# A change to a kernel

A Trainium2 kernel in raw Bass. Each change is traced through the code before it is run; then its result is given, and at the end why.

## The inputs

From the reference program:

~~~python
kernel_name = 'mk_flamingo_gated_d2_seqx_r8_6ca507'
~~~

The reference program's inputs, by name, type and shape:

~~~text
x: float32 [16, 128, 256]
ctx_2048: float32 [16, 128, 256]
mask_BxSx4224_bf0: bool [16, 128, 528]
g_xattn: float32 [2]
g_ffn: float32 [2]
L0_xattn_encoding: float32 [2, 1, 1, 256, 8]
L0_xattn_Wq: float32 [128, 128]
L0_xattn_bq: float32 [128]
L0_xattn_Wk: float32 [128, 128]
L0_xattn_bk: float32 [128]
L0_xattn_Wv: float32 [128, 128]
L0_xattn_bv: float32 [128]
L0_xattn_Wm: float32 [128, 128]
L0_xattn_bm: float32 [128]
L0_ffn_w1: float32 [1024, 256]
L0_ffn_w2: float32 [256, 1024]
L1_xattn_wq: float32 [256, 256]
L1_xattn_wk: float32 [256, 256]
L1_xattn_wv: float32 [256, 256]
L1_xattn_wo: float32 [256, 256]
L1_ffn_gate_w: float32 [8, 256]
L1_ffn_w_gate: float32 [8, 256, 176]
L1_ffn_w_up: float32 [8, 256, 176]
L1_ffn_w_down: float32 [8, 176, 256]
L1_ffn_sw_gate: float32 [256, 704]
L1_ffn_sw_up: float32 [256, 704]
L1_ffn_sw_down: float32 [704, 256]
L1_ffn_shared_gate_w: float32 [256, 1]
~~~

## The kernel

This version passes the check below. Parts that the changes do not touch are left out, as marked.

~~~python
from contextlib import ExitStack
import numpy as np
import concourse.bass as bass
from concourse import mybir
F32 = mybir.dt.float32
BF16 = mybir.dt.bfloat16
F16 = mybir.dt.float16
ALU = mybir.AluOpType
ACT = mybir.ActivationFunctionType
AX = mybir.AxisListType
P = 128
B = 16
D = 256
H, HD = 16, 8
INNER = 1024
E, I, IS = 8, 176, 704
HID = E * I + IS
NCH = -(-HID // P)
NCO = E + 1
GROUP = 4
NG = B // GROUP
EPS = 1e-5
# ... lines 23 to 26 left out
class At:
    def __init__(self, half, odd, rep=None):
        self.half, self.odd = half, odd
        self.rep = 2 * half + odd if rep is None else rep
    def plus(self, k):
        n = self.odd + k
        return At(self.half + n // 2, n % 2, self.rep + k)
    @property
    def b(self):
        return self.half * 2 + self.odd
    def count(self, per, more):
# ... lines 38 to 49 stand in the diff
    ctx = ExitStack()
    with ctx:
        def sb(name, shape, dt=F32):
            return ctx.enter_context(nc.sbuf_tensor(name, shape, dt))
        def sem(name):
            return ctx.enter_context(nc.semaphore(name))
# ... lines 56 to 69 left out
        first = Arena("first_arena", 15360)
        qst = first([2, H, D], BF16)
        kst = first([2, H, D], BF16)
        pT = first([8, 2 * D])
        vst = first([2, 2, H, 32])
# ... lines 75 to 80 stand in the diff
        w1 = second([2, INNER])
        w2 = second([8, D])
        second.at = 0
        wgu_hi = second([2, 2 * HID], F16)
        wgu_lo = second([2, 2 * HID], F16)
        third = Arena("third_arena", 9856)
# ... lines 87 to 92 left out
        third.at = 0
        kTc = third([2, 2, D])
        vc = third([2, 2, D])
        xc = third([2, D])
        xcT = third([2, 2, P])
        qTc = third([2, 2, P])
        pc = third([2, D])
        pcT = third([2, P])
# ... lines 101 to 108 stand in the diff
        self_ = third([NCH * P], rows=3 * NCO)
        sel = third([NCH * P], BF16, rows=3 * NCO)
        cT = third([B * P], BF16, rows=3 * NCO)
# ... lines 112 to 120 left out
        fourth.at = 0
        xT_hi = fourth([2, B * P], F16)
        xT_lo = fourth([2, B * P], F16)
        xd = fourth([2, D])
        xdT = fourth([2, 2, P])
        x_all = sb("x_all", [P, B, D])
        stat = sb("stat", [P, B, 2])
        bnst = sb("bnst", [P, 2, 6])
        agg = sb("agg", [P, 2])
        rstd = sb("rstd", [P, B])
        half_pow = sb("half_pow", [P, 2 * B])
        ident = sb("ident", [P, P])
        identb = sb("identb", [P, P], BF16)
        gates = sb("gates", [P, 4])
        tg = sb("tg", [P, 4])
        pair = [ctx.enter_context(nc.psum_tensor(f"pair{n}", [P, 1024], F32)) for n in range(3)]
        last2 = [ctx.enter_context(nc.psum_tensor(f"bank{n}", [P, 512], F32)) for n in range(6, 8)]
        bank = [pair[n // 2][:, (n % 2) * 512:(n % 2) * 512 + 512] for n in range(6)]
# ... lines 139 to 147 left out
        onesf = sb("onesf", [P, P])
# ... lines 149 to 157 left out
        den = sb("den", [P, B])
        nrm = sb("nrm", [P, 2])
# ... lines 160 to 167 stand in the diff
        cf = sb("cf", [P, B, NCO])
        cfr = sb("cfr", [P, B, NCO])
        cfp = sb("cfp", [P, B, 3, NCO], BF16)
# ... lines 171 to 176 stand in the diff
        s_xiT = sem("x_rounded_turned")
        s_xiTs = sem("x_rounded_turned_stored")
# ... lines 179 to 209 left out
        s_yC = sem("attention_output_done")
        s_xC = sem("x_updated_c")
# ... lines 212 to 218 stand in the diff
        s_xdTs = sem("xdT_stored")
        s_xr = sem("x_scaled")
        s_vb = sem("vector_step_b")
        s_ur = sem("vector_step_routing")
# ... lines 223 to 230 stand in the diff
        s_rta = sem("routing_exp_done")
        s_cT = sem("coefficients_turned")
        s_cTs = sem("coefficients_turned_stored")
        s_g = sem("gate_done")
# ... lines 235 to 241 stand in the diff
        s_x = [sem(f"x_loaded_{g}") for g in range(4)]
# ... lines 243 to 245 left out
        s_pool0 = sem("prepared_by_gpsimd")
# ... lines 247 to 278 left out
        s_apart = {e: sem(f"apart_{n}") for n, e in enumerate(
# ... lines 280 to 284 left out
        s_out = sem("stored")
# ... lines 286 to 292 stand in the diff
        o_scr = nc.dram_tensor("o_scratch", (4, 32, 4 * D), F32).ap()
        psS = pair
        psST = [bank[4], bank[5]]
        psPV = bank[6]
        psM = bank[7]
        psMb = bank[7].bitcast(BF16)
        psXT, psH = bank[7].bitcast(BF16), [pair[0][:, :], pair[1][:, :]]
# ... lines 300 to 307 stand in the diff
            def __call__(self, ins):
# ... lines 309 to 311 left out
            def wait(self):
                self.eng.wait_ge(self.s, self.base + self.n)
        def apart(eng):
            eng.sem_inc(s_apart[eng.engine], 1)
        @block.sync
        def _(sp):
# ... lines 318 to 323 left out
            sp.dma_start(ident[:, :], a["ident"]).then_inc(s_cst, 16)
# ... lines 325 to 374 left out
            def step(at):
                last, nxt, two, three = at.plus(-1), at.plus(1), at.plus(2), at.plus(3)
# ... lines 377 to 394 left out
            load_ctx(At(0, 0))
            sp.wait_ge(s_prep, 1)
            sp.wait_ge(s_pool0, 6)
            step(At(-1, 0))
            step(At(-1, 1))
# ... lines 400 to 411 stand in the diff
                    sp.wait_ge(s_oC, at.count(1, -1))
                sp.dma_start(kTc[:, at.odd, :, 0:P],
                             a["ctxT"][bass.ds(at.b, 1)].rearrange("b (c p) s -> p (b c) s", p=P))\
                  .then_inc(s_kv[at.odd], 16)
                sp.dma_start(vc[:, at.odd, 0, :], a["ctx"][bass.ds(at.b, 1)]
# ... lines 417 to 423 stand in the diff
        @block.gpsimd
        def _(pool):
            ch = Chain(pool, s_pool0)
            ch(nc.gpsimd.memset(half_pow[:, 0:B], -0.5))
            ch(nc.gpsimd.memset(half_pow[:, B:2 * B], 0.5))
# ... lines 429 to 436 left out
            def split(at, w, used, ready, written):
                pool.wait_ge(used, at.count(1, 1))
                if at.rep >= 2:
                    pool.wait_ge(written[at.odd], at.half * 32)
                base = at.count(8, 4 * w)
                def done(ins, k):
# ... lines 443 to 471 left out
            nc.gpsimd.tensor_tensor(rstd[:, :], rstd[:, :], half_pow[:, 0:B], ALU.pow)\
              .then_inc(s_pool0, 1)
            pool.wait_ge(s_b0, PB_NORM)
            nc.gpsimd.tensor_tensor(tb[:, 3, :], tb[:, 3, :], half_pow[:, B:2 * B], ALU.pow)\
              .then_inc(s_pool0, 1)
            def norm_b(at):
# ... lines 478 to 480 left out
                nc.gpsimd.tensor_tensor(nrm[:, at.odd:at.odd + 1], ssq[:, at.odd:at.odd + 1],
                                        half_pow[:, B:B + 1], ALU.pow).then_inc(s_nr, 1)
            steps(pool, norm_b, 0, B, 2, 2)
# ... lines 484 to 492 stand in the diff
            nc.scalar.activation(tg[:, :], gates[:, :], ACT.Tanh).then_inc(s_act0, 1)
            def exp(at, h):
# ... lines 495 to 497 left out
                nc.scalar.activation(pT[:, h % 8, :], psST[h % 2][:, :], ACT.Exp,
                                     scale=float(HD) ** -0.5).then_inc(s_exp, 1)
            def store_o(at, pair):
# ... lines 501 to 503 left out
                nc.scalar.activation(o_sb[:, 2 * pair:2 * pair + 2, :],
                                     psPV[:, :].rearrange("p (g n) -> p g n", g=2),
                                     ACT.Copy).then_inc(s_oe, 1)
            def store_max(at, hf):
                act.wait_ge(s_mt, at.count(2, hf + 1))
                if at.rep >= 1:
                    last = at.plus(-1)
                    act.wait_ge(s_mx[last.odd][hf], last.half * 16 + 16)
                nc.scalar.activation(nmT[:, hf, :], psMb[0:16, 0:D], ACT.Copy).then_inc(s_me, 1)
# ... lines 513 to 523 left out
            def step(at):
                nxt, last = at.plus(1), at.plus(-1)
# ... lines 526 to 557 left out
            def gelu(at):
# ... lines 559 to 561 left out
                nc.scalar.activation(h1[:, :], psH[at.odd], ACT.Gelu,
                                     scale=tb[:, 6, bass.ds(at.b, 1)]).then_inc(s_g1, 1)
# ... lines 564 to 574 left out
            def store_hT(at):
# ... lines 576 to 578 left out
                nc.scalar.activation(hT[:, at.odd, :, :], psHT.rearrange("p (c s) -> p c s", c=8),
                                     ACT.Copy, bias=-ROUND).then_inc(s_hTs, 1)
            def act_b(at):
                last, nxt, two = at.plus(-1), at.plus(1), at.plus(2)
# ... lines 583 to 586 left out
                if last.real():
                    store_hT(last)
# ... lines 589 to 591 left out
            act_b(At(-1, 0))
# ... lines 593 to 600 stand in the diff
                        act.wait_ge(s_oC, nxt.count(1, -1))
                    nc.scalar.activation(vc[:, nxt.odd, 1, :], psV[:, 0:D], ACT.Copy)\
                      .then_inc(s_vCs, 1)
                if at.real():
# ... lines 605 to 607 left out
                    nc.scalar.activation(pcT[:, :, :],
                                         psTp[:, 0:D].rearrange("p (c s) -> p c s", c=2),
                                         ACT.Copy).then_inc(s_pTs, 1)
                if two.real():
                    act.wait_ge(s_xcT, two.count(1, 1))
                    if two.rep >= 2:
                        act.wait_ge(s_vC, two.count(1, -1))
                    nc.scalar.activation(xcT[:, two.odd, :, :],
                                         psTx[:, 0:D].rearrange("p (c s) -> p c s", c=2),
                                         ACT.Copy).then_inc(s_xcTs, 1)
                if at.real():
# ... lines 619 to 621 left out
                    nc.scalar.activation(oTc[:, :, :],
                                         psO[:, 0:D].rearrange("p (c s) -> p c s", c=2),
                                         ACT.Copy).then_inc(s_oCs, 1)
                if nxt.real():
                    act.wait_ge(s_mC, nxt.count(1, 1))
                    if nxt.rep >= 2:
                        act.wait_ge(s_pT, nxt.count(1, -1))
# ... lines 629 to 673 stand in the diff
            pe.wait_ge(s_prep, 3)
# ... lines 675 to 683 left out
            def project_k(at):
                pe.wait_ge(s_ctx[at.odd], at.half * 16 + 16)
# ... lines 686 to 744 left out
            def step(at):
                last, nxt, two, three = at.plus(-1), at.plus(1), at.plus(2), at.plus(3)
                old = at.plus(-2)
# ... lines 748 to 808 left out
            def turn_x(at):
                pe.wait_ge(s_xi, at.count(1, 1))
                if at.rep >= 1:
                    pe.wait_ge(s_xiTs, at.count(1, 0))
                for c in range(2):
                    ins = nc.tensor.transpose(psXT[:, c * P:c * P + P],
                                              xi[:, at.odd, c * P:c * P + P], identb[:, :])
                ins.then_inc(s_xiT, 1)
# ... lines 817 to 843 left out
            def step_b(at):
                last, old, two = at.plus(-1), at.plus(-2), at.plus(2)
# ... lines 846 to 849 left out
                if last.real():
                    turn_h(last)
                if two.real():
                    hidden(two)
            step_b(At(-1, 0))
# ... lines 855 to 863 stand in the diff
                        pe.wait_ge(s_qkCs, nxt.count(1, 0))
# ... lines 865 to 872 left out
                if last.real():
                    pe.wait_ge(s_oCs, last.count(1, 1))
                    if last.rep >= 1:
                        pe.wait_ge(s_xC, last.count(1, 0))
# ... lines 877 to 895 left out
                if two.real():
                    pe.wait_ge(s_xc, two.count(1, 1))
                    if two.rep >= 1:
                        pe.wait_ge(s_xcTs, two.count(1, 0))
# ... lines 900 to 903 left out
                if nxt.real():
                    pe.wait_ge(s_qkCs, nxt.count(1, 1))
                    pe.wait_ge(s_kv[nxt.odd], nxt.half * 32 + 32)
# ... lines 907 to 912 left out
                if at.real():
# ... lines 914 to 916 left out
                    for e in range(2):
                        for c in range(2):
                            ins = nc.tensor.matmul(psO[:, e * P:e * P + P],
# ... lines 920 to 1000 stand in the diff
            dve.wait_ge(s_dve, 1)
            nc.vector.memset(kst[MAXROW:MAXROW + 2, :, :, :], 1.0).then_inc(s_prep, 1)
            for b in range(B):
                if b % 4 == 0:
                    dve.wait_ge(s_x[b // 4], 16)
                nc.vector.bn_stats(bnst[:, b % 2, :], x_all[:, b, :]).then_inc(s_dve, 1)
                dve.wait_ge(s_dve, 2 + 2 * b)
                nc.vector.bn_aggr(stat[:, b, :], bnst[:, b % 2, :]).then_inc(s_dve, 1)
# ... lines 1009 to 1019 left out
            nc.vector.scalar_tensor_tensor(tgbm[:, :], smallA[:, 5:6], tg[:, 0:1], psM[:, 0:1],
                                           ALU.mult, ALU.add).then_inc(s_prep, 1)
# ... lines 1022 to 1029 left out
            def rotate(at, w, made, used, ready):
# ... lines 1031 to 1033 left out
                for i in range(2):
                    ins = nc.vector.scalar_tensor_tensor(
# ... lines 1036 to 1061 left out
            def update(at):
                dve.wait_ge(s_wm, at.count(1, 1))
                xb = x_all[:, bass.ds(at.b, 1), :].rearrange("p b d -> p (b d)")
# ... lines 1065 to 1080 left out
            def step(at):
                old, nxt, two, three = at.plus(-2), at.plus(1), at.plus(2), at.plus(3)
# ... lines 1083 to 1161 left out
            def xb(at):
                return x_all[:, bass.ds(at.b, 1), :].rearrange("p b d -> p (b d)")
# ... lines 1164 to 1192 left out
            def step_b(at):
                old, three = at.plus(-2), at.plus(3)
# ... lines 1195 to 1197 left out
                def scale(k, make):
# ... lines 1199 to 1204 left out
                scale(1, lambda: nc.vector.tensor_reduce(col(0), h2[:, at.odd, :], AX.X, ALU.max,
                                                         apply_absolute_value=True))
# ... lines 1207 to 1248 left out
            ts(rstd[:, :], var, EPS, None, ALU.add).then_inc(s_c0, 1)
            dve.wait_ge(s_pool0, 10)
            def normal_c(at):
                if at.rep >= 2:
                    dve.wait_ge(s_xcT, at.count(1, -1))
                ts(xc[:, at.odd, :], xb(at), stat[:, bass.ds(at.b, 1), 0],
# ... lines 1255 to 1260 stand in the diff
                        dve.wait_ge(s_sC, nxt.count(1, -1))
# ... lines 1262 to 1266 left out
                if last.real():
                    dve.wait_ge(s_yC, last.count(1, 1))
                    dve.wait_ge(s_rC, last.count(1, 1))
                    nc.vector.scalar_tensor_tensor(xb(last), psYC[:, 0:D], smc[:, last.odd, 3:4],
                                                   xb(last), ALU.mult, ALU.add).then_inc(s_xC, 1)
# ... lines 1272 to 1277 left out
                if at.real():
                    dve.wait_ge(s_r0, at.count(1, 1))
                    if at.rep >= 2:
                        dve.wait_ge(s_xC, at.count(1, -1))
                    ts(smc[:, at.odd, 3:4], smc[:, at.odd, 2:3], tg[:, 1:2], None, ALU.mult)\
                        .then_inc(s_rC, 1)
                if three.real():
# ... lines 1285 to 1341 stand in the diff
            u(nc.vector.tensor_reduce(den[:, :], l8, AX.X, ALU.max))
            u.wait()
            wide = lambda t: t.unsqueeze(2).to_broadcast([P, B, E])
            tt(rk[:, 0, :, :], l8, wide(den[:, :]), ALU.subtract).then_inc(s_rt, 1)
# ... lines 1346 to 1376 left out
            u(nc.vector.tensor_copy(cfp[:, :, 0, :], cf[:, :, :]))
            u.wait()
            u(tt(cfr[:, :, :], cf[:, :, :], cfp[:, :, 0, :], ALU.subtract))
            u.wait()
# ... lines 1381 to 1404 stand in the diff
    swap = np.array([(d ^ 1) * H + hf * 8 + h for hf in range(2) for d in range(HD) for h in range(8)])
# ... lines 1406 to 1415 left out
    flat = lambda w: w.transpose(1, 0, 2).reshape(D, E * I)
    wgu = np.concatenate([flat(f("L1_ffn_w_gate")), f("L1_ffn_sw_gate"),
                          flat(f("L1_ffn_w_up")), f("L1_ffn_sw_up")], 1)
    wd = np.zeros((NCH * P, D), np.float32)
    wd[:HID] = np.concatenate([f("L1_ffn_w_down").reshape(E * I, D), f("L1_ffn_sw_down")], 0)
    expert = np.minimum(np.arange(NCH * P) // I, E)
    sel = np.tile(np.arange(NCO)[:, None] == expert[None, :], (3, 1)).astype(np.float32)
# ... lines 1423 to 1448 left out
~~~

## The check

Each version is built for the chip and then run in the instruction-level simulator with its race detector on. The run must end, and the outputs must be finite and agree with the reference within bounds. A version can fail by a data race, a semaphore race, a deadlock, NaN or inf, wrong values, a read of memory that it has not written, or a refusal by the build. The simulator fills memory that was never written with NaN and refuses most reads of bytes that still belong to an earlier tile.

## Change 1, to the kernel above

~~~diff
--- before.py
+++ after.py
@@ -38,12 +38,16 @@
         return self.half * (2 * per) + (self.odd * per + more)
     def real(self):
         return 0 <= self.rep < B
-def steps(eng, body, first, last, lead, tail):
+def steps(eng, body, first, last, lead, tail, cut=None, between=None):
     for n in range(first, lead):
         body(At(n // 2, n % 2))
-    with eng.Fori(lead // 2, (B - tail) // 2) as half:
-        body(At(half, 0, lead))
-        body(At(half, 1, lead + 1))
+    marks = [lead] + [cut] * (cut is not None) + [B - tail]
+    for k in range(len(marks) - 1):
+        if k:
+            between()
+        with eng.Fori(marks[k] // 2, marks[k + 1] // 2) as half:
+            body(At(half, 0, marks[k]))
+            body(At(half, 1, marks[k] + 1))
     for n in range(B - tail, last):
         body(At(n // 2, n % 2))
 def build(nc, a, out):
@@ -75,6 +79,10 @@
         o_sb = first([4, D])
         first.at = 0
         wgu = first([2, 2 * HID])
+        first.at = 0
+        wd_hi = first([NCH, D], F16)
+        wd_lo = first([NCH, D], F16)
+        first.at = 2 * 2 * HID
         wd = first([NCH, D])
         wC = first([4, 2, D])
         second = Arena("second_arena", 2 * 2 * HID)
@@ -101,8 +109,9 @@
         oTc = third([2, P])
         third.at = 0
         gs = third([2, 512])
-        hu = third([2, 512])
-        hd = third([3, 512])
+        hu = third([3, 512])
+        hd_hi = third([2, 512], F16)
+        hd_lo = third([2, 512], F16)
         third.at = 0
         cmp_ = third([2, B * E * E])
         third.at = 9 * 512
@@ -160,8 +169,12 @@
         tq = sb("tq", [P, 2, 8])
         smc = sb("smc", [P, 2, 4])
         wr = sb("wr", [P, 2, NCO])
+        wmp = sb("wmp", [P, 2, 8])
         wmax = sb("wmax", [P, 2])
-        wmaxr = sb("wmaxr", [1, P])
+        wmaxr = sb("wmaxr", [1, 2])
+        wsc = sb("wsc", [P, 8])
+        vard = sb("vard", [P, 2])
+        rstdd = sb("rstdd", [P, 2])
         lg = sb("lg", [P, B, NCO])
         rk = sb("rk", [P, 4, B, E])
         tri = sb("tri", [P, 2, E * E])
@@ -171,6 +184,7 @@
         s_wB = sem("ffn_weights_loaded")
         s_wC = sem("attention_weights_loaded")
         s_wD = sem("expert_weights_loaded")
+        s_wS = sem("sel_loaded")
         s_b0 = sem("prepared_b")
         s_b1 = sem("prepared_b_scalar")
         s_xi = sem("x_rounded")
@@ -212,7 +226,6 @@
         s_bnC = sem("bn_stats_done_c")
         s_stC = sem("stats_ready_c")
         s_d0 = sem("prepared_d")
-        s_d1 = sem("prepared_d_scalar")
         s_dP = sem("prepared_d_tensor")
         s_xd = sem("xd_ready")
         s_xdT = sem("xd_turned")
@@ -223,8 +236,17 @@
         s_ws = sem("weights_summed")
         s_c1 = sem("max_found_c")
         s_r0 = sem("sum_inverted_step")
+        s_vd = sem("variance_ready_d")
+        s_rsd = sem("rstd_ready_d")
+        s_wmp = sem("weight_maxima_of_pieces")
+        s_whi = sem("weights_high_parts")
+        s_wlo = sem("weights_low_parts")
+        s_sel = sem("sel_ready")
         s_xhi = sem("xT_hi_stored")
         s_xlo = sem("xT_lo_stored")
+        s_hu = sem("up_taken")
+        s_hh = sem("hidden_high_part")
+        s_hl = sem("hidden_low_part")
         s_lg = sem("logits_done")
         s_lgs = sem("logits_stored")
         s_rt = sem("routing_step")
@@ -235,7 +257,6 @@
         s_u = sem("up_done")
         s_c = sem("coefficients_spread")
         s_si = sem("silu_done")
-        s_t = sem("gate_times_up")
         s_hd = sem("hidden_ready_d")
         s_dn = sem("down_done")
         s_yD = sem("outputs_ready")
@@ -286,7 +307,7 @@
         block = ctx.enter_context(nc.Block())
         CONST_DMAS = 6
         PB_RSTD, PB_NORM, PB_DONE = 1, 2, 3
-        PD_WMAX, PD_DONE = 5, 6
+        PD_COMBINED, PD_ROW, PD_SCALES = 1, 2, 6
         RT_DONE = 2
         q_scr = [nc.dram_tensor(f"q_scratch_{u}", (2, NPART * HD, 8 * D), BF16).ap() for u in range(2)]
         k_scr = [nc.dram_tensor(f"k_scratch_{u}", (2, NPART * HD, 8 * D), BF16).ap() for u in range(2)]
@@ -300,8 +321,21 @@
         psHT = pair[2][:, :]
         psYB = bank[6]
         psTx, psTp, psQK, psV, psO, psSc, psYC = bank[0:7]
-        psTd, psLg = bank[4:6], bank[6:8]
+        psTd = bank[7]
+        psWm = bank[7]
         psG, psU, psC, acc = bank[4:6], bank[6:8], bank[0:2], pair[1][:, :]
+        GU_PIECE, DN_PIECE = 2 * 2 * HID // 8, NCH * D // 8
+        def rows_of(c):
+            return min(P, HID - (c % NCH) * P)
+        def slot(c):
+            return c % NCH % 2
+        def hu_slot(c):
+            return 2 if c % NCH == NCH - 1 else c % NCH % 2
+        def exists(g, c):
+            return c >= 0 or not (isinstance(g, int) and g == 0)
+        def wait_slot(eng, s_used, g, c):
+            if exists(g, c - 2):
+                eng.wait_ge(s_used, g * NCH + max(c - 1, min(c, 0)))
         class Chain:
             def __init__(self, eng, s):
                 self.eng, self.s, self.n, self.base = eng, s, 0, 0
@@ -400,12 +434,12 @@
             steps(sp, step, 0, B + 1, 4, 4)
             sp.wait_ge(s_xA, B)
             sp.dma_start(wC[:, :, :, :], a["wC"]).then_inc(s_wC, 16)
+            sp.dma_start(wr[:, :, :], a["wr"]).then_inc(s_wC, 16)
             sp.dma_start(wgu[:, :, :], a["wgu"]).then_inc(s_wD, 16)
             sp.dma_start(wd[:, :, :], a["wd"]).then_inc(s_wD, 16)
-            sp.dma_start(wr[:, :, :], a["wr"]).then_inc(s_wD, 16)
             sp.dma_start(tri[:, :, :], a["tri"].partition_broadcast(P)).then_inc(s_wD, 16)
             sp.wait_ge(s_xB, B)
-            sp.dma_start(self_, a["sel"]).then_inc(s_wD, 16)
+            sp.dma_start(self_, a["sel"]).then_inc(s_wS, 16)
             def load_keys(at):
                 if at.rep >= 2:
                     sp.wait_ge(s_sC, at.count(1, -1))
@@ -417,7 +451,7 @@
                              .rearrange("b s d -> (b s) d")).then_inc(s_kv[at.odd], 16)
             steps(sp, load_keys, 0, B, 2, 2)
             for g in range(NG):
-                sp.wait_ge(s_yD, g + 2)
+                sp.wait_ge(s_yD, g + 1)
                 sp.dma_start(out[GROUP * g:GROUP * g + GROUP].rearrange("b s d -> s b d"),
                              x_all[:, GROUP * g:GROUP * g + GROUP, :]).then_inc(s_out, 16)
             sp.wait_ge(s_out, 16 * NG)
@@ -484,9 +518,15 @@
             pool.wait_ge(s_c0, 1)
             nc.gpsimd.tensor_tensor(rstd[:, :], rstd[:, :], half_pow[:, 0:B], ALU.pow)\
               .then_inc(s_pool0, 1)
-            pool.wait_ge(s_d0, 1)
-            nc.gpsimd.tensor_tensor(rstd[:, :], rstd[:, :], half_pow[:, 0:B], ALU.pow)\
-              .then_inc(s_pool0, 1)
+            pool.wait_ge(s_wS, 16)
+            nc.gpsimd.tensor_copy(sel, self_).then_inc(s_sel, 1)
+            def rstd_d(at):
+                pool.wait_ge(s_vd, at.count(1, 1))
+                if at.rep >= 2:
+                    pool.wait_ge(s_xd, at.count(1, -1))
+                nc.gpsimd.tensor_tensor(rstdd[:, at.odd:at.odd + 1], vard[:, at.odd:at.odd + 1],
+                                        half_pow[:, 0:1], ALU.pow).then_inc(s_rsd, 1)
+            steps(pool, rstd_d, 0, B, 2, 2)
         @block.scalar
         def _(act):
             act.wait_ge(s_cst, 16 * CONST_DMAS)
@@ -593,8 +633,17 @@
             act_b(At(-1, 1))
             steps(act, act_b, 0, B + 1, 4, 4)
             act.wait_ge(s_xB, B)
+            flat = lambda t: t.rearrange("p a b -> p (a b)")
+            def high_part(n, at, src, dst, size, scale):
+                cols = bass.ds(at.count(size, -n * size), size)
+                nc.scalar.activation(flat(dst)[:, cols], flat(src)[:, cols], ACT.Copy,
+                                     scale=scale).then_inc(s_whi, 1)
             def act_c(at):
-                nxt, two = at.plus(1), at.plus(2)
+                nxt, two, old, older = at.plus(1), at.plus(2), at.plus(-2), at.plus(-3)
+                if older.real():
+                    act.wait_ge(s_lg, older.count(1, 1))
+                    nc.scalar.activation(lg[:, bass.ds(older.b, 1), :].rearrange("p b e -> p (b e)"),
+                                         psTd[:, D:D + NCO], ACT.Copy).then_inc(s_lgs, 1)
                 if nxt.real():
                     act.wait_ge(s_vC, nxt.count(1, 1))
                     if nxt.rep >= 2:
@@ -629,45 +678,54 @@
                     nc.scalar.activation(pc[:, nxt.odd, :], psSc[:, 0:D], ACT.Exp,
                                          bias=smc[:, nxt.odd, 0:1], scale=float(D) ** -0.5,
                                          accum_out=smc[:, nxt.odd, 1:2]).then_inc(s_eC, 1)
+                if old.real():
+                    act.wait_ge(s_xdT, old.count(1, 1))
+                    turned = psTd[:, 0:D].rearrange("p (c s) -> p c s", c=2)
+                    nc.scalar.activation(xT_hi[:, :, bass.ds(old.b * P, P)], turned, ACT.Copy)
+                    if old.rep >= 2:
+                        act.wait_ge(s_xlo, old.count(1, -1))
+                        act.wait_ge(s_lg, old.count(1, -1))
+                    nc.scalar.activation(xdT[:, old.odd, :, :], turned, ACT.Copy)\
+                      .then_inc(s_xdTs, 1)
+                if 8 <= at.rep < 12:
+                    high_part(8, at, wgu, wgu_hi, 2 * GU_PIECE, wsc[:, 2:3])
+                elif 12 <= at.rep < 16:
+                    if at.rep == 12:
+                        act.wait_ge(s_wlo, 4)
+                    high_part(12, at, wd, wd_hi, 2 * DN_PIECE, wsc[:, 3:4])
             act_c(At(-1, 0))
             act_c(At(-1, 1))
-            steps(act, act_c, 0, B, 2, 2)
-            act.wait_ge(s_xC, B)
-            act.wait_ge(s_d0, PD_WMAX)
-            nc.scalar.activation(wgu_hi[:, :, :], wgu[:, :, :], ACT.Copy, scale=wmax[:, 1:2])\
-              .then_inc(s_d1, 1)
-            def act_route(at):
-                act.wait_ge(s_xdT, at.count(1, 1))
-                for c in range(2):
-                    ins = nc.scalar.activation(xT_hi[:, c, bass.ds(at.b * P, P)],
-                                               psTd[at.odd][:, c * P:c * P + P], ACT.Copy)
-                ins.then_inc(s_xhi, 1)
-                if at.rep >= 2:
-                    act.wait_ge(s_xlo, at.count(1, -1))
-                    act.wait_ge(s_lg, at.count(1, -1))
-                nc.scalar.activation(xdT[:, at.odd, :, :],
-                                     psTd[at.odd][:, 0:D].rearrange("p (c s) -> p c s", c=2),
-                                     ACT.Copy).then_inc(s_xdTs, 1)
-                act.wait_ge(s_lg, at.count(1, 1))
-                nc.scalar.activation(lg[:, bass.ds(at.b, 1), :].rearrange("p b e -> p (b e)"),
-                                     psLg[at.odd][:, 0:NCO], ACT.Copy).then_inc(s_lgs, 1)
-            steps(act, act_route, 0, B, 2, 2)
+            steps(act, act_c, 0, B + 3, 4, 4, 8, lambda: act.wait_ge(s_d0, PD_SCALES))
             act.wait_ge(s_rt, 1)
             nc.scalar.activation(rk[:, 0, :, :], rk[:, 0, :, :], ACT.Exp).then_inc(s_rta, 1)
             nc.scalar.activation(cf[:, :, E], lg[:, :, E], ACT.Exp, scale=-1.0).then_inc(s_rta, 1)
-            for g in range(NG):
-                act.wait_ge(s_cT, g + 1)
-                nc.scalar.activation(cT[:, g * 512:g * 512 + 512],
-                                     bank[g].bitcast(BF16)[0:3 * NCO, 0:512], ACT.Copy)\
-                  .then_inc(s_cTs, 1)
-            act.sem_inc(s_si, 1)
-            with act.Fori(0, NG) as g:
+            def silu(g, c):
+                n = rows_of(c)
+                act.wait_ge(s_g, g * NCH + (c + 1))
+                wait_slot(act, s_hu, g, c)
+                nc.scalar.activation(gs[0:n, slot(c), :], psG[slot(c)][0:n, :], ACT.Silu,
+                                     scale=wsc[0:n, 0:1]).then_inc(s_si, 1)
+            def high_hidden(g, c):
+                n = rows_of(c)
+                act.wait_ge(s_hd, g * NCH + (c + 1))
+                wait_slot(act, s_dn, g, c)
+                nc.scalar.activation(hd_hi[0:n, slot(c), :], hu[0:n, hu_slot(c), :], ACT.Copy)\
+                  .then_inc(s_hh, 1)
+            def act_group(g):
                 for c in range(NCH):
-                    rows = min(P, HID - c * P)
-                    act.wait_ge(s_g, g * NCH + (c + 1))
-                    act.wait_ge(s_t, g * NCH + max(c, 1))
-                    nc.scalar.activation(gs[0:rows, c % 2, :], psG[c % 2][0:rows, :], ACT.Silu,
-                                         scale=wmax[0:rows, 0:1]).then_inc(s_si, 1)
+                    silu(g, c)
+                    if not exists(g, 0 - 1) and c == 1:
+                        for k in range(NG):
+                            act.wait_ge(s_cT, k + 1)
+                            nc.scalar.activation(cT[:, k * 512:k * 512 + 512],
+                                                 bank[k].bitcast(BF16)[0:3 * NCO, 0:512], ACT.Copy)\
+                              .then_inc(s_cTs, 1)
+                    if exists(g, c - 1):
+                        high_hidden(g, c - 1)
+            act_group(0)
+            with act.Fori(1, NG) as g:
+                act_group(g)
+            high_hidden(NG - 1, NCH - 1)
         @block.tensor
         def _(pe):
             pe.wait_ge(s_cst, 16 * CONST_DMAS)
@@ -855,9 +913,16 @@
             step_b(At(-1, 1))
             steps(pe, step_b, 0, B + 2, 4, 4)
             pe.wait_ge(s_xB, B)
-            pe.wait_ge(s_wC, 16)
+            pe.wait_ge(s_wC, 32)
             def step_c(at):
                 last, nxt, two = at.plus(-1), at.plus(1), at.plus(2)
+                old, older = at.plus(-2), at.plus(-3)
+                if older.real():
+                    pe.wait_ge(s_xdTs, older.count(1, 1))
+                    for c in range(2):
+                        ins = nc.tensor.matmul(psTd[:, D:D + NCO], xdT[:, older.odd, c, :],
+                                               wr[:, c, :], start=(c == 0), stop=(c == 1))
+                    ins.then_inc(s_lg, 1)
                 if nxt.real():
                     pe.wait_ge(s_xcTs, nxt.count(1, 1))
                     if nxt.rep >= 1:
@@ -920,81 +985,89 @@
                                                    vc[:, at.odd, c, e * P:e * P + P],
                                                    pcT[:, c, :], start=(c == 0), stop=(c == 1))
                     ins.then_inc(s_oC, 1)
+                if old.real():
+                    pe.wait_ge(s_xd, old.count(1, 1))
+                    if old.rep >= 1:
+                        pe.wait_ge(s_lgs, old.count(1, 0))
+                    for c in range(2):
+                        ins = nc.tensor.transpose(psTd[:, c * P:c * P + P],
+                                                  xd[:, old.odd, c * P:c * P + P], ident[:, :])
+                    ins.then_inc(s_xdT, 1)
+            def largest_weights():
+                pe.wait_ge(s_d0, PD_COMBINED)
+                pe.wait_ge(s_xdTs, 6)
+                for k in range(2):
+                    ins = nc.tensor.transpose(psWm[0:1, k * P:k * P + P], wmax[:, k:k + 1],
+                                              ident[:, :])
+                ins.then_inc(s_dP, 1)
+                pe.wait_ge(s_d0, PD_ROW)
+                nc.tensor.matmul(psWm[:, D:D + 2], onesf[0:1, :], wmaxr[0:1, :],
+                                 start=True, stop=True).then_inc(s_dP, 1)
+                pe.wait_ge(s_d0, PD_SCALES)
             step_c(At(-1, 0))
             step_c(At(-1, 1))
-            steps(pe, step_c, 0, B + 1, 4, 2)
-            pe.wait_ge(s_xC, B)
-            pe.wait_ge(s_d0, 2)
-            nc.tensor.transpose(bank[0][0:1, 0:P], wmax[:, 0:1], ident[:, :]).then_inc(s_dP, 1)
-            pe.wait_ge(s_d0, 3)
-            nc.tensor.matmul(bank[0][:, 256:257], onesf[0:1, :], wmaxr[0:1, 0:1],
-                             start=True, stop=True).then_inc(s_dP, 1)
-            def turn_x(at):
-                pe.wait_ge(s_xd, at.count(1, 1))
-                if at.rep >= 2:
-                    pe.wait_ge(s_xdTs, at.count(1, -1))
-                for c in range(2):
-                    ins = nc.tensor.transpose(psTd[at.odd][:, c * P:c * P + P],
-                                              xd[:, at.odd, c * P:c * P + P], ident[:, :])
-                ins.then_inc(s_xdT, 1)
-            def logits(at):
-                pe.wait_ge(s_xdTs, at.count(1, 1))
-                if at.rep >= 2:
-                    pe.wait_ge(s_lgs, at.count(1, -1))
-                for c in range(2):
-                    ins = nc.tensor.matmul(psLg[at.odd][:, 0:NCO], xdT[:, at.odd, c, :],
-                                           wr[:, c, :], start=(c == 0), stop=(c == 1))
-                ins.then_inc(s_lg, 1)
-            def pe_route(at):
-                turn_x(at)
-                logits(at)
-            pe.wait_ge(s_wD, 16 * 5)
-            steps(pe, pe_route, 0, B, 2, 2)
-            pe.wait_ge(s_rt, RT_DONE)
-            for b in range(B):
-                ins = nc.tensor.transpose(
-                    bank[b // 4].bitcast(BF16)[0:3 * NCO, (b % 4) * P:(b % 4) * P + P],
-                    cfp[:, b, :, :].rearrange("p a e -> p (a e)"), identb[:, :])
-                if b % 4 == 3:
-                    ins.then_inc(s_cT, 1)
-            pe.wait_ge(s_cTs, NG)
-            pe.wait_ge(s_d0, PD_DONE)
-            pe.sem_inc(s_dn, 1)
-            with pe.Fori(0, NG) as g:
-                def down(c):
-                    rows = min(P, HID - c * P)
-                    pe.wait_ge(s_hd, g * NCH + (c + 2))
-                    if c == 0:
-                        pe.wait_ge(s_yD, g + 1)
-                    for n in range(GROUP):
-                        ins = nc.tensor.matmul(acc[:, n * D:n * D + D],
-                                               hd[0:rows, c % 3, n * P:n * P + P],
-                                               wd[0:rows, c, :], start=(c == 0 and n % 2 == 0),
-                                               stop=(c == NCH - 1), skip_group_check=True)
-                    ins.then_inc(s_dn, 1)
+            steps(pe, step_c, 0, B + 3, 4, 4, 8, largest_weights)
+            def gate_up(g, c):
+                n = rows_of(c)
+                for ps, first_col, free, done in ((psG, 0, s_si, s_g), (psU, HID, s_hu, s_u)):
+                    wait_slot(pe, free, g, c)
+                    if n < P:
+                        apart(pe)
+                    k = 0
+                    for d in range(2):
+                        cols = slice(first_col + c * P, first_col + c * P + n)
+                        for w, x in ((wgu_hi, xT_hi), (wgu_hi, xT_lo), (wgu_lo, xT_hi)):
+                            ins = nc.tensor.matmul(ps[slot(c)][0:n, :], w[:, d, cols],
+                                                   x[:, d, bass.ds(g * 512, 512)],
+                                                   start=(k == 0), stop=(k == 5))
+                            k += 1
+                    ins.then_inc(done, 1)
+            def spread(g, c):
+                wait_slot(pe, s_hd, g, c)
+                apart(pe)
+                first_token, unit = (g * 512, c * P) if c >= 0 else (g * 512 - 512, (c + NCH) * P)
+                nc.tensor.matmul(psC[slot(c)], sel[:, unit:unit + P],
+                                 cT[:, bass.ds(first_token, 512)], start=True, stop=True)\
+                  .then_inc(s_c, 1)
+            def down(g, c):
+                n, chunk = rows_of(c), c % NCH
+                pe.wait_ge(s_hl, g * NCH + (c + 1))
+                if chunk == 0 and exists(g, -1):
+                    pe.wait_ge(s_yD, g)
+                for t in range(GROUP):
+                    tokens = slice(t * P, t * P + P)
+                    for k, (h, w) in enumerate(((hd_hi, wd_hi), (hd_lo, wd_hi), (hd_hi, wd_lo))):
+                        ins = nc.tensor.matmul(acc[:, t * D:t * D + D], h[0:n, slot(c), tokens],
+                                               w[0:n, chunk, :],
+                                               start=(chunk == 0 and t % 2 == 0 and k == 0),
+                                               stop=(chunk == NCH - 1 and k == 2),
+                                               skip_group_check=True)
+                ins.then_inc(s_dn, 1)
+            def pe_group(g):
                 for c in range(NCH):
-                    rows = min(P, HID - c * P)
-                    for ps, first_col, free, done in ((psG, 0, s_si, s_g), (psU, HID, s_t, s_u)):
-                        pe.wait_ge(free, g * NCH + max(c, 1))
-                        if rows < P:
-                            apart(pe)
-                        k = 0
-                        for d in range(2):
-                            cols = slice(first_col + c * P, first_col + c * P + rows)
-                            for w, x in ((wgu_hi, xT_hi), (wgu_hi, xT_lo), (wgu_lo, xT_hi)):
-                                ins = nc.tensor.matmul(ps[c % 2][0:rows, :], w[:, d, cols],
-                                                       x[:, d, bass.ds(g * 512, 512)],
-                                                       start=(k == 0), stop=(k == 5))
-                                k += 1
-                        ins.then_inc(done, 1)
-                    pe.wait_ge(s_hd, g * NCH + max(c, 1))
-                    apart(pe)
-                    nc.tensor.matmul(psC[c % 2], sel[:, c * P:c * P + P],
-                                     cT[:, bass.ds(g * 512, 512)], start=True, stop=True)\
-                      .then_inc(s_c, 1)
-                    if c >= 1:
-                        down(c - 1)
-                down(NCH - 1)
+                    gate_up(g, c)
+                    if not exists(g, -1) and c == 1:
+                        pe.wait_ge(s_rt, RT_DONE)
+                        for b in range(B):
+                            ins = nc.tensor.transpose(
+                                bank[b // 4].bitcast(BF16)[0:3 * NCO, (b % 4) * P:(b % 4) * P + P],
+                                cfp[:, b, :, :].rearrange("p a e -> p (a e)"), identb[:, :])
+                            if b % 4 == 3:
+                                ins.then_inc(s_cT, 1)
+                        pe.wait_ge(s_cTs, NG)
+                    if exists(g, c - 1):
+                        spread(g, c - 1)
+                    if exists(g, c - 2):
+                        down(g, c - 2)
+            pe.wait_ge(s_sel, 1)
+            pe.wait_ge(s_wlo, 8)
+            pe.wait_ge(s_xlo, B)
+            pe_group(0)
+            with pe.Fori(1, NG) as g:
+                pe_group(g)
+            spread(NG - 1, NCH - 1)
+            down(NG - 1, NCH - 2)
+            down(NG - 1, NCH - 1)
         @block.vector
         def _(dve):
             nc.vector.memset(kst[:, :, :, :].bitcast(F32), 0.0).then_inc(s_dve, 1)
@@ -1255,6 +1328,7 @@
                    rstd[:, bass.ds(at.b, 1)], ALU.subtract, ALU.mult).then_inc(s_xc, 1)
             def step_c(at):
                 last, nxt, three = at.plus(-1), at.plus(1), at.plus(3)
+                old, older = at.plus(-2), at.plus(-3)
                 if nxt.real():
                     dve.wait_ge(s_qkC, nxt.count(1, 1))
                     if nxt.rep >= 2:
@@ -1285,57 +1359,74 @@
                     normal_c(three)
                 if last.real():
                     stats_2(last, s_bnC)
+                if older.real():
+                    dve.wait_ge(s_xdTs, older.count(1, 1))
+                    cols = bass.ds(older.b * P, P)
+                    tt(xT_lo[:, :, cols], xdT[:, older.odd, :, :], xT_hi[:, :, cols],
+                       ALU.subtract).then_inc(s_xlo, 1)
+                if old.real():
+                    normal_d(old)
                 if nxt.real():
                     dve.wait_ge(s_sC, nxt.count(1, 1))
                     nc.vector.tensor_reduce(mxc[:, nxt.odd:nxt.odd + 1], psSc[:, 0:D], AX.X,
                                             ALU.max, negate=True).then_inc(s_c1, 1)
                 if last.real():
                     stats_3(last, s_bnC, s_stC)
+                    if last.rep >= 2:
+                        dve.wait_ge(s_rsd, last.count(1, -1))
+                    ts(vard[:, last.odd:last.odd + 1], agg[:, 1:2], EPS, None, ALU.add)\
+                        .then_inc(s_vd, 1)
                 if nxt.real():
                     dve.wait_ge(s_c1, nxt.count(1, 1))
                     if nxt.rep >= 2:
                         dve.wait_ge(s_eC, nxt.count(1, -1))
                     ts(smc[:, nxt.odd, 0:1], mxc[:, nxt.odd:nxt.odd + 1], float(D) ** -0.5, None,
                        ALU.mult).then_inc(s_mC, 1)
+                if 0 <= at.rep < 8:
+                    if at.rep == 0:
+                        dve.wait_ge(s_wD, 48)
+                    for k, w, size in ((0, wgu, GU_PIECE), (1, wd, DN_PIECE)):
+                        ins = nc.vector.tensor_reduce(wmp[:, k, bass.ds(at.b, 1)],
+                                                      flat(w)[:, bass.ds(at.count(size, 0), size)],
+                                                      AX.X, ALU.max, apply_absolute_value=True)
+                    ins.then_inc(s_wmp, 1)
+                elif 8 <= at.rep < 12:
+                    low_part(8, at, wgu, wgu_hi, wgu_lo, 2 * GU_PIECE, wsc[:, 2:3], 0)
+                elif 12 <= at.rep < 16:
+                    low_part(12, at, wd, wd_hi, wd_lo, 2 * DN_PIECE, wsc[:, 3:4], 4)
+            flat = lambda t: t.rearrange("p a b -> p (a b)")
+            def low_part(n, at, src, high, low, size, scale, done):
+                cols = bass.ds(at.count(size, -n * size), size)
+                dve.wait_ge(s_whi, at.count(1, 1 - n + done))
+                nc.vector.scalar_tensor_tensor(flat(low)[:, cols], flat(src)[:, cols], scale,
+                                               flat(high)[:, cols], ALU.mult, ALU.subtract)\
+                  .then_inc(s_wlo, 1)
+            def largest_weights():
+                dve.wait_ge(s_wmp, 8)
+                nc.vector.tensor_reduce(wmax[:, :], wmp[:, :, :], AX.X, ALU.max).then_inc(s_d0, 1)
+                dve.wait_ge(s_dP, 1)
+                nc.vector.tensor_reduce(wmaxr[:, :], psWm[0:1, 0:D]
+                                        .rearrange("p (k n) -> p k n", k=2), AX.X, ALU.max)\
+                  .then_inc(s_d0, 1)
+                dve.wait_ge(s_dP, 2)
+                ts(wsc[:, 0:2], psWm[:, D:D + 2], 1e-30, None, ALU.max).then_inc(s_d0, 1)
+                dve.wait_ge(s_d0, 3)
+                nc.vector.reciprocal(wsc[:, 2:4], wsc[:, 0:2]).then_inc(s_d0, 1)
+                ts(wsc[:, 6:7], wsc[:, 0:1], wsc[:, 0:1], 2.0, ALU.mult, ALU.mult)\
+                    .then_inc(s_d0, 1)
+                dve.wait_ge(s_d0, 5)
+                ts(wsc[:, 4:5], wsc[:, 2:3], 0.5, None, ALU.mult)
+                ts(wsc[:, 5:6], wsc[:, 6:7], wsc[:, 1:2], None, ALU.mult).then_inc(s_d0, 1)
+            def normal_d(at):
+                dve.wait_ge(s_rsd, at.count(1, 1))
+                if at.rep >= 2:
+                    dve.wait_ge(s_xdT, at.count(1, -1))
+                ts(xd[:, at.odd, :], xb(at), stat[:, bass.ds(at.b, 1), 0],
+                   rstdd[:, at.odd:at.odd + 1], ALU.subtract, ALU.mult).then_inc(s_xd, 1)
             normal_c(At(0, 0))
             step_c(At(-1, 0))
             step_c(At(-1, 1))
-            steps(dve, step_c, 0, B + 1, 4, 4)
-            dve.wait_ge(s_stC, B)
-            ts(rstd[:, :], var, EPS, None, ALU.add).then_inc(s_d0, 1)
-            dve.wait_ge(s_wD, 16 * 5)
-            nc.vector.tensor_reduce(wmax[:, 0:1], wgu.rearrange("p c n -> p (c n)"), AX.X, ALU.max,
-                                    apply_absolute_value=True).then_inc(s_d0, 1)
-            dve.wait_ge(s_dP, 1)
-            nc.vector.tensor_reduce(wmaxr[:, 0:1], bank[0][0:1, 0:P], AX.X, ALU.max)\
-              .then_inc(s_d0, 1)
-            dve.wait_ge(s_dP, 2)
-            ts(wmax[:, 0:1], bank[0][:, 256:257], 1e-30, None, ALU.max).then_inc(s_d0, 1)
-            dve.wait_ge(s_d0, 4)
-            nc.vector.reciprocal(wmax[:, 1:2], wmax[:, 0:1]).then_inc(s_d0, 1)
-            dve.wait_ge(s_d1, 1)
-            for c in range(2):
-                nc.vector.scalar_tensor_tensor(wgu_lo[:, c, :], wgu[:, c, :], wmax[:, 1:2],
-                                               wgu_hi[:, c, :], ALU.mult, ALU.subtract)
-            nc.vector.tensor_copy(sel, self_).then_inc(s_d0, 1)
-            dve.wait_ge(s_pool0, 11)
-            def normal_d(at):
-                if at.rep >= 2:
-                    dve.wait_ge(s_xdT, at.count(1, -1))
-                ts(xd[:, at.odd, :], xb(at), stat[:, bass.ds(at.b, 1), 0],
-                   rstd[:, bass.ds(at.b, 1)], ALU.subtract, ALU.mult).then_inc(s_xd, 1)
-            def step_r(at):
-                if at.plus(1).real():
-                    normal_d(at.plus(1))
-                if at.real():
-                    dve.wait_ge(s_xdTs, at.count(1, 1))
-                    cols = bass.ds(at.b * P, P)
-                    for c in range(2):
-                        ins = tt(xT_lo[:, c, cols], xdT[:, at.odd, c, :],
-                                 xT_hi[:, c, cols], ALU.subtract)
-                    ins.then_inc(s_xlo, 1)
-            step_r(At(-1, 1))
-            steps(dve, step_r, 0, B, 2, 2)
+            steps(dve, step_c, 0, B + 3, 4, 4, 8, largest_weights)
             u = Chain(dve, s_ur)
             dve.wait_ge(s_lgs, B)
             l8 = lg[:, :, 0:E]
@@ -1381,24 +1472,38 @@
             u(nc.vector.tensor_copy(cfp[:, :, 1, :], cfr[:, :, :]))
             u.wait()
             tt(cfp[:, :, 2, :], cfr[:, :, :], cfp[:, :, 1, :], ALU.subtract).then_inc(s_rt, 1)
-            for s_credit in (s_t, s_hd, s_yD):
-                dve.sem_inc(s_credit, 1)
-            with dve.Fori(0, NG) as g:
+            def take_up(g, c):
+                n = rows_of(c)
+                dve.wait_ge(s_si, g * NCH + (c + 1))
+                dve.wait_ge(s_u, g * NCH + (c + 1))
+                nc.vector.scalar_tensor_tensor(hu[0:n, hu_slot(c), :], psU[slot(c)][0:n, :],
+                                               wsc[0:n, 4:5], gs[0:n, slot(c), :],
+                                               ALU.mult, ALU.mult).then_inc(s_hu, 1)
+            def weigh(g, c):
+                n, h = rows_of(c), hu[0:rows_of(c), hu_slot(c), :]
+                dve.wait_ge(s_hu, g * NCH + (c + 1))
+                dve.wait_ge(s_c, g * NCH + (c + 1))
+                tt(h, h, psC[slot(c)][0:n, :], ALU.mult).then_inc(s_hd, 1)
+                dve.wait_ge(s_hh, g * NCH + (c + 1))
+                tt(hd_lo[0:n, slot(c), :], h, hd_hi[0:n, slot(c), :], ALU.subtract)\
+                    .then_inc(s_hl, 1)
+            def add_group(g, first_batch):
+                dve.wait_ge(s_dn, g * NCH)
+                xg = x_all[:, bass.ds(first_batch, GROUP), :].rearrange("p b d -> p (b d)")
+                nc.vector.scalar_tensor_tensor(xg, acc, wsc[:, 5:6], xg, ALU.mult, ALU.add)\
+                  .then_inc(s_yD, 1)
+            def dve_group(g):
                 for c in range(NCH):
-                    rows = min(P, HID - c * P)
-                    dve.wait_ge(s_si, g * NCH + (c + 2))
-                    dve.wait_ge(s_u, g * NCH + (c + 1))
-                    nc.vector.scalar_tensor_tensor(hu[0:rows, c % 2, :], psU[c % 2][0:rows, :],
-                                                   wmax[0:rows, 0:1], gs[0:rows, c % 2, :],
-                                                   ALU.mult, ALU.mult).then_inc(s_t, 1)
-                    dve.wait_ge(s_t, g * NCH + (c + 2))
-                    dve.wait_ge(s_c, g * NCH + (c + 1))
-                    dve.wait_ge(s_dn, g * NCH + max(c - 1, 1))
-                    tt(hd[0:rows, c % 3, :], hu[0:rows, c % 2, :], psC[c % 2][0:rows, :],
-                       ALU.mult).then_inc(s_hd, 1)
-                dve.wait_ge(s_dn, g * NCH + (NCH + 1))
-                xg = x_all[:, bass.ds(g * GROUP, GROUP), :].rearrange("p b d -> p (b d)")
-                tt(xg, acc, xg, ALU.add).then_inc(s_yD, 1)
+                    take_up(g, c)
+                    if exists(g, c - 1):
+                        weigh(g, c - 1)
+                    if c == 1 and exists(g, -1):
+                        add_group(g, g * GROUP - GROUP)
+            dve_group(0)
+            with dve.Fori(1, NG) as g:
+                dve_group(g)
+            weigh(NG - 1, NCH - 1)
+            add_group(NG, (NG - 1) * GROUP)
 def host_arrays(i):
     f = lambda n: np.asarray(i[n])
     qk = np.array([d * H + hf * 8 + h for hf in range(2) for d in range(HD) for h in range(8)])
~~~

### Trace

1. Hunks in order.
 - `steps` gains `cut` and `between`.
 - First arena: `wd_hi`, `wd_lo` laid over `wgu`.
 - Third arena: `hu` gets 3 slots; `hd` becomes `hd_hi` and `hd_lo`; `cmp_` stays at offset 0.
 - Small tensors: `wmp`, `wsc`, `vard`, `rstdd`; `wmaxr` becomes [1,2].
 - Semaphores: `s_wS`, `s_vd`, `s_rsd`, `s_wmp`, `s_whi`, `s_wlo`, `s_sel`, `s_hu`, `s_hh`, `s_hl` are new; `s_d1`, `s_t` go.
 - `psTd` and `psWm` are bank 7.
 - Helpers: `rows_of`, `slot`, `hu_slot`, `exists`, `wait_slot`.
 - SP: `wr` moves to `s_wC`, `self_` to `s_wS`; the output wait is `g + 1`.
 - GpSimd: copies `sel`, computes `rstdd`.
 - ACT, PE, DVE: routing preparation moves into `step_c`, and the expert loop is skewed with group 0 peeled.

2. Sizes. HID = 8*176+704 = 2112, NCH = 17, last chunk 64 rows. `wd_hi` and `wd_lo` take 2176 words each, 4352 in all, inside `wgu`'s 8448. `first.at = 2 * 2 * HID` = 8448 puts `wd` after it; `wd` 4352 and `wC` 2048 end at 14848 of 15360. `gs` 1024, `hu` 1536 and both `hd` parts 1024 end at 3584, as before. `sel` starts at 6784, `cT` ends at 8896 of 9856. These fit.

3. `steps(..., 4, 4, 8, between)`: marks are [4, 8, 12]. Trips half=2,3 carry rep 4/5, trips half=4,5 carry rep 8/9, and 12 to 18 are unrolled. `0 <= at.rep < 8` covers exactly 8 steps, `8 <= at.rep < 12` four, `12 <= at.rep < 16` four. Pieces: GU_PIECE = 1056 and 8 of them give 8448; 2112*4 = 8448; DN 544*8 = 4352. At b=8 the column is 8*2112-8*2112 = 0; at b=15 it is 3*1088 = 3264. All are in bounds.

4. Does `wd_hi` overwrite `wgu` too early? ACT at rep 12 has `act.wait_ge(s_wlo, 4)`, and those four are DVE's last reads of `wgu`. DVE's `wd_lo` waits `s_whi` at b-7, which is 5 at b=12, behind ACT's own reads on a FIFO engine. That overlay is ordered.

5. Bank 7 in `step_c`. PE at rep r does logits r-3 after `s_xdTs` r-2, then turns r-2 after `s_lgs` r-2. ACT reads the logits at the start of rep r and the turned x at its end. At r=7: `s_xdTs` 5, `s_lgs` 5, then `s_xdT` 6 and `s_xdTs` 6. `largest_weights` asks for `s_xdTs` 6, so ACT has finished with the bank. `s_d0` runs 1 `wmax`, 2 row, 3 bounded scale, 4 reciprocal, 5 `wsc` column 6, 6 column 5. PE waits 1, 2, 6 and DVE waits `s_dP` 1, 2. No cycle appears, and no read overlaps a PE write.

6. `vard` and `rstdd`: at b=5 the add waits `s_rsd` 4, GpSimd waits `s_vd` 6 and `s_xd` 4, and `normal_d` waits `s_rsd` 6. Both slots are protected. The body of `stats_3` is left out, so its wait on `agg` cannot be read. For loads, `s_wD` 48 equals wgu, wd and tri; `s_wC` 32 equals wC and wr.

7. Scales: `wsc` 4 = 1/(2m0), column 6 = 2*m0*m0, column 5 = 2*m0*m0*m1. `hu` is the true product over 2*m0*m0, and `acc` is multiplied by column 5, so the factors cancel. With a normalised row (norm 16) and scaled weights (norm at most 16), gate times up is at most 256*256/2 = 32768 before coefficients, below the fp16 limit.

8. Expert loop across a group border, g=1. Is chunk -1 (slot 0) in conflict with chunk 0 (slot 0)? `spread(1,-1)` waits `s_hd` 16; `spread(1,0)` waits `s_hd` 17. `high_hidden(1,-1)` waits `s_dn` 16, supplied by `down(1,-2)` at PE's c=0; `high_hidden(1,0)` waits `s_dn` 17, from `down(1,-1)` at c=1. `hu_slot` gives chunk 16 its own slot 2. `add_group(1, 0)` waits `s_dn` 17, and `down(1,0)` at c=2 waits `s_yD` 1. The final totals are `s_dn` 68 and `s_yD` 4, the latter met by SP's `g + 1`. These counts close without a cycle.

9. PSUM in peeled group 0: `gate_up(0,0)` and `(0,1)` use banks 4 to 7, and the turned coefficients use banks 0 to 3. `s_cTs` NG holds `spread(0,0)` until ACT has emptied them. The start flag in `down` falls on t=0 and t=2, one per bank; t=1 and t=3 find clear bits and overwrite, as the Trainium skill's PSUM page describes.

10. What holds ACT's first `gs` write? Removed was `act.wait_ge(s_cT, g + 1)` ahead of every silu. `s_cT` came from PE after `s_rt` RT_DONE = 2, so every routing instruction of DVE had ended. Now ACT does `act.wait_ge(s_rt, 1)`, two Exp activations, then `silu(0, 0)` with `act.wait_ge(s_g, 1)`; `wait_slot` is empty because `exists(0, -2)` is false. `s_g` 1 comes from `gate_up(0,0)`, which needs `s_sel` 1, `s_wlo` 8 and `s_xlo` 16. DVE posts the latter two before routing starts, so none of them covers routing.

11. Which bytes? `gs = third([2, 512])` at `third.at = 0` covers words 0 to 1023. `cmp_ = third([2, B * E * E])`, also at 0, covers words 0 to 2047 (2*16*64). ACT's `gs[0:128, 0, :]` takes words 0 to 511 and slot 1 takes 512 to 1023, all in the first half of `cmp_`.

12. When does DVE use `cmp_`? From `dve.wait_ge(s_lgs, B)` to the subtract posting `s_rt` 1, the printed lines touch only `lg`, `den` and `rk`. The printed end, `cfp`/`cfr`, does not touch it either. Its use as routing scratch for expert comparisons can therefore only be in the left-out lines 1346 to 1376, after `s_rt` 1 and before `s_rt` 2. ACT waits for nothing DVE posts there before the two silus; the `s_cT` wait comes only after `silu(0,1)`. The two accesses are unordered on every schedule.

13. Is DVE's own `hu` write (1024 to 2559) also a fault? No: `take_up` follows routing's `u.wait()` calls on DVE's queue. PE's early gate/up writes only PSUM. The `gs` overlay stands alone.

14. Weighing: bank 7, the weight overlay, the skewed counts and the scales close. The early silu write into live `cmp_` bytes has no ordering edge, and the race detector should report ACT against DVE there before wrong values matter. The residual doubt is only that the uses of `cmp_` are unprinted. The forecast is a data race.

Verdict before the run: it fails with a data race (chance of passing: 8 in 100).

### Result

The version failed with a data race.

~~~text
PsumBankConflict: PSUM bank conflict (core 0): Activation READ(bank7) and the earlier PE WRITE(bank7) both use PSUM bank 7, partitions 0-31, and nothing orders them: the earlier instruction is PE instruction #2504 and engine Activation is only synchronized with PE instructions through #2485.
Prior Instruction I-5010 :  PE Matmult out=[dt.float32@bank7_set:[[512, 128], [1, 512]]] in=[dt.float16@fourth_arena_set:[[11264, 128], [1, 512]], dt.float16@second_arena_set+2240:[[16896, 128], [1, 128]]] start_tensor_calc=True stop_tensor_calc=False tile_size=(128, 128) tile_position=(0, 0) 
Current Instruction I-2108 : ACT Activation wait:S[logits_done]>=16 out=[dt.float32@lg_set+135:[[144, 128], [1, 9]]] in=[dt.float32@bank7_set+256:[[512, 128], [1, 9]], 0, 1, 0] func=ActivationFunctionType.Copy  update:S[logits_stored]++1
~~~

## Trying a fix

The message sets PE's I-5010 (#2504) against ACT's I-2108; ACT is synchronized with PE only through #2485. I-5010 reads `second_arena_set+2240`, which is HID 2112 + 128: the first up matmul of `gate_up(0, 1)`, into `psU[1]`, bank 7. I-2108 copies batch 15's logits (+135 = 15*9) from column D = 256 of that bank. Before `pe_group(0)`, the change makes PE wait for `s_sel`, `s_wlo` and `s_xlo`; none follows that copy. PE needs `s_lgs` B there, the copy's own semaphore.

Steps 10 to 12 name a different overlap: `gs` lies on `cmp_`, likely still in use before `s_rt` 2. ACT should wait for `RT_DONE` before `act_group(0)`; moving `cmp_` within the third arena would need a new overlay.

~~~diff
--- before.py
+++ after.py
@@ -723,4 +723,5 @@
                     if exists(g, c - 1):
                         high_hidden(g, c - 1)
+            act.wait_ge(s_rt, RT_DONE)
             act_group(0)
             with act.Fori(1, NG) as g:
@@ -1063,4 +1064,5 @@
             pe.wait_ge(s_wlo, 8)
             pe.wait_ge(s_xlo, B)
+            pe.wait_ge(s_lgs, B)
             pe_group(0)
             with pe.Fori(1, NG) as g:
~~~

`s_lgs` reaches 16 with the copy that the message names, so bank 7 is free before any gate or up matmul. `s_rt` 2 follows all of DVE's routing, whose ACT inputs are posted before the new wait, so no cycle appears; PE's first two gate/up chunks can still precede routing. The counts across group borders close. What remains is code that the failed run had not reached: the skewed loop, its unprinted routing lines and the fp16 split's accuracy. Chance of passing: 85 in 100.

The patched version failed with a data race.

~~~text
RaceCondition: Single-core race (core 0)
WRITE(third_arena) without proper synchronization with prior op READ(third_arena) which is DVE instruction #940, but this WRITE is only synchronized with DVE instructions through #939.
Prior Instruction I-8265 : DVE TensorTensor wait:S[hidden_high_part]>=1 out=[dt.float16@third_arena_set+6144:[[19712, 128], [1, 512]]] in=[dt.float32@third_arena_set+1024:[[9856, 128], [1, 512]], dt.float16@third_arena_set+5120:[[19712, 128], [1, 512]]] op=AluOpType.subtract  update:S[hidden_low_part]++1
[cut]
~~~

### A second try, on top of the first

The first fault is gone: the run passes the logits copy. Another one that it hid shows. The prior read, DVE #940, is `weigh(0, 0)`'s subtract: it reads `hu` slot 0 (word 1024) and `hd_hi` slot 0 (half-word 5120). The writer's line is cut. By the code it is `take_up(0, 2)`, the next DVE instruction, which rewrites `hu` slot 0. Its waits reach #939, the multiply, through ACT's `s_hd` 1, but count no `s_hl`; queue order does not satisfy the detector. The change's two-slot `hu` with its split `weigh` set this off.

`take_up(g, c)` must wait for the subtract before it, `s_hl` at `g * NCH + (c - 1)`. `wait_slot` would ask for a later subtract at c = 0 and deadlock. The same wait covers every border and slot 2.

~~~diff
--- before.py
+++ after.py
@@ -1477,4 +1477,6 @@
             def take_up(g, c):
                 n = rows_of(c)
+                if exists(g, c - 2):
+                    dve.wait_ge(s_hl, g * NCH + (c - 1))
                 dve.wait_ge(s_si, g * NCH + (c + 1))
                 dve.wait_ge(s_u, g * NCH + (c + 1))
~~~

Before `take_up(g, c)` DVE has issued exactly g * 17 + c - 1 subtracts, at c = 0 and 1 too, so the wait is always met by earlier work and cannot deadlock. It orders every reuse of a `hu` slot after both readers, ACT's being covered through `s_hh`. The `gs`, `hd_hi`, `hd_lo` and PSUM slots already have ordering through `s_hu` and `s_dn`. What is left is the unreached rest: group borders and the accuracy of the split weights. Chance of passing: 84 in 100.

The patched version passed the check.

The passing run confirms both added orders, `s_lgs` before PE's bank 7 writes and `s_hl` before `hu` reuse; it was not run on a chip. The first cures the named fault, though only `gate_up(0, 1)`'s up matmuls need it. `RT_DONE` gives up the silus' overlap with routing; it rests on left-out lines, and no run tested it alone. The second cause's "two-slot `hu`" is inexact: `hu = third([3, 512])`. The PSUM slots are freed through `s_si`, `s_hu`, `s_hd` and `s_yD`, where the second try names `s_hu` and `s_dn`.

## Why change 1 failed

The deciding rule comes from the message and the Trainium skill's PSUM page: two engines on one bank and quadrant must be ordered. Before the change, `pe.wait_ge(s_rt, RT_DONE)` preceded the whole expert loop, and routing began with `dve.wait_ge(s_lgs, B)`; the change moved that wait behind chunk 1. By that page an overlap on a chip raises `PSUM_COLLISION` and spoils the read; an earlier overwrite would replace the logits. The 18 matmuls (12 + 6) between the last logits matmul and the write order nothing.

The second fault's rule comes from its message: a compute instruction's write needs a wait or an explicit drain that covers an earlier compute instruction's read, on the same engine too. Before the change, `dve.wait_ge(s_t, g * NCH + (c + 2))` counted a multiply issued after the last read of the other `hu` slot. The new `s_hu` wait in `weigh` counts one issued before that read. The message shows the detector's rule alone; no run shows that a chip, where both instructions follow one another on DVE's FIFO queue, would spoil that read.

The trace in hindsight. The outcome was reached by another cause: ACT's `gs` against DVE's `cmp_`, where the run named PE against ACT in bank 7. Steps 10 to 12 decided it; step 12 rested on left-out lines for the use of `cmp_`, and no message settles it.

Step 5, "no read overlaps a PE write", holds among the bank 7 writes of `step_c` and `largest_weights`, but is false at the tail, where `gate_up(0, 1)` writes. Step 9 listed "banks 4 to 7" without testing the last logits copy. Step 13, "The `gs` overlay stands alone", and step 14, which counts bank 7 among what "close", are false for the same reason.

Step 8 checked `hu_slot` for chunk 16 but not the reuse of slots 0 and 1 by `take_up` after `weigh`'s subtract. The patched version keeps the `gs` overlay on `cmp_` and makes ACT wait for routing.

To carry over. When work is moved ahead of a wait that once stood before a whole loop, list every PSUM bank the moved matmuls write and find the wait that covers the last reader of each, including the final trip of the preceding pipeline. When a loop is skewed, do the same for each reused slot, also where reader and writer share an engine.
